# A change to a kernel

A Trainium2 kernel in raw Bass. Each change is traced through the code before it is run; then its result is given, and at the end why.

## The inputs

From the reference program:

~~~python
kernel_name = 'mk_xattn_seq_d4_seqx_r4_5b8101'
~~~

The reference program's inputs, by name, type and shape:

~~~text
x: float32 [32, 128, 256]
ctx_1024: float32 [32, 128, 256]
mask_SxS2_ik0: int32 [128, 128]
mask_Bx1x1xS2_if1: int32 [32, 1, 1, 128]
L0_xattn_Wq1: float32 [16, 256, 16]
L0_xattn_Wk1: float32 [16, 256, 16]
L0_xattn_Wv1: float32 [16, 256, 16]
L0_xattn_Wq2: float32 [16, 256, 16]
L0_xattn_Wk2: float32 [16, 256, 16]
L0_xattn_Wv2: float32 [16, 256, 16]
L0_xattn_ln1_g: float32 [256]
L0_xattn_ln1_b: float32 [256]
L0_xattn_ln2_g: float32 [256]
L0_xattn_ln2_b: float32 [256]
L0_xattn_ln3_g: float32 [256]
L0_xattn_ln3_b: float32 [256]
L0_xattn_fc1_w: float32 [256, 256]
L0_xattn_fc1_b: float32 [256]
L0_xattn_fc2_w: float32 [256, 256]
L0_xattn_fc2_b: float32 [256]
L1_xattn_self_wq: float32 [256, 256]
L1_xattn_self_bq: float32 [256]
L1_xattn_self_wk: float32 [256, 256]
L1_xattn_self_bk: float32 [256]
L1_xattn_self_wv: float32 [256, 256]
L1_xattn_self_bv: float32 [256]
L1_xattn_self_wo: float32 [256, 256]
L1_xattn_self_bo: float32 [256]
L1_xattn_cross_wq: float32 [256, 256]
L1_xattn_cross_bq: float32 [256]
L1_xattn_cross_wk: float32 [256, 256]
L1_xattn_cross_bk: float32 [256]
L1_xattn_cross_wv: float32 [256, 256]
L1_xattn_cross_bv: float32 [256]
L1_xattn_cross_wo: float32 [256, 256]
L1_xattn_cross_bo: float32 [256]
L1_xattn_ff_w1: float32 [256, 1024]
L1_xattn_ff_b1: float32 [1024]
L1_xattn_ff_w2: float32 [1024, 256]
L1_xattn_ff_b2: float32 [256]
L1_xattn_n1_g: float32 [256]
L1_xattn_n1_b: float32 [256]
L1_xattn_n2_g: float32 [256]
L1_xattn_n2_b: float32 [256]
L1_xattn_n3_g: float32 [256]
L1_xattn_n3_b: float32 [256]
L2_xattn_Wq: float32 [256, 1024]
L2_xattn_bq: float32 [1024]
L2_xattn_Wk: float32 [256, 1024]
L2_xattn_bk: float32 [1024]
L2_xattn_Wv: float32 [256, 1024]
L2_xattn_bv: float32 [1024]
L2_xattn_Wo: float32 [1024, 256]
L2_xattn_bo: float32 [256]
L2_xattn_gamma: float32 [256]
L2_xattn_beta: float32 [256]
L3_xattn_W_qkv: float32 [768, 256]
L3_xattn_b_qkv: float32 [768]
L3_xattn_W_o: float32 [256, 256]
L3_xattn_b_o: float32 [256]
L3_xattn_ln_gamma: float32 [256]
L3_xattn_ln_beta: float32 [256]
~~~

## The kernel

This version passes the check below. Parts that the changes do not touch are left out, as marked.

~~~python
from contextlib import ExitStack
import numpy as np
import concourse.bass as bass
from concourse import mybir
ALU = mybir.AluOpType
ACT = mybir.ActivationFunctionType
AX_X = mybir.AxisListType.X
F32 = mybir.dt.float32
F32R = mybir.dt.float32r
BF16 = mybir.dt.bfloat16
I32 = mybir.dt.int32
P = 128
BATCH, SEQ, D, HEADS = 32, 128, 256, 16
# ... lines 14 to 16 left out
STREAMS = 4
ROUNDS = BATCH // STREAMS
ATTS = 6
HU = HEADS // 2
# ... lines 21 to 23 left out
WIDE = 4
MASKED_BY_LENGTH = (0, 1)
# ... lines 26 to 30 left out
COLUMN_BIASES = [("f0", FF0), ("q2", D), ("k2", D), ("q3", D), ("k3", D), ("f1", FF1),
# ... lines 32 to 47 left out
CB_AT, CB_COLS = offsets(COLUMN_BIASES, lambda n: n // P)
ROW_AT, ROW_COLS = offsets(ROWS)
CONSTS = [("ident", P), ("causal", P), ("khead", 4), ("qhead", HU), ("iota", P)]
C_AT, C_COLS = offsets(CONSTS)
LN_OF = {("att", 0): "ln0", ("att", 1): "ln1", ("ff", 1): "lnf", ("att", 2): "ln2", ("att", 3): "ln3",
         ("ff", 3): "lnh", ("att", 4): "ln4", ("att", 5): "ln5"}
XT_AFTER = [None, ("att", 0), ("att", 1), ("ff", 1), ("att", 2), ("att", 3), ("ff", 3), ("att", 4)]
XT_FOR_ATT = [0, 1, 3, 4, 6, 7]
def make_order():
    extra = {}
# ... lines 58 to 65 stand in the diff
        2: [(3, 0, "E1"), (3, 1, "E2"), (3, 2, "E3"), (5, 0, "K"), (5, 1, "XT", 4), (6, 0, "Q"), (7, 0, "V")],
        3: [(3, 0, "E1"), (3, 1, "E2"), (3, 2, "E3"), (4, 1, "XT", 5), (4, 2, "F1", 0), (4, 2, "F1", 1), (5, 1, "F2"),
            (5, 2, "K", 0), (6, 0, "K", 1), (6, 1, "XT", 6), (6, 2, "Q", 0), (6, 2, "Q", 1), (7, 0, "V", 0),
            (7, 1, "V", 1)],
        4: [(3, 0, "E3"), (5, 0, "K"), (5, 1, "XT", 7), (6, 0, "Q"), (7, 0, "V")],
        5: [(3, 0, "E1"), (3, 1, "E2"), (3, 2, "E3")],
    }
    for s in range(STREAMS):
        for a, pieces in plan.items():
            for step, slot, kind, *c in pieces:
                b = a + (kind in ("K", "Q", "V", "L"))
                put(8 * a + 2 * s + step, slot, kind, *((s,) if kind in ("CT", "CM") else (c[0], s) if kind == "XT"
                    else (b, s, c[0] if c else 0)))
# ... lines 79 to 84 stand in the diff
        out += [("S", n + 1)] * live(n + 1)
        out += [("PV", n - 1, 0)] * live(n - 1)
        out += extra.pop((n, 1), [])
        out += [("PV", n - 1, 1)] * live(n - 1)
        out += extra.pop((n, 2), [])
# ... lines 90 to 95 stand in the diff
    return n // (2 * STREAMS), n // 2 % STREAMS, n % 2
# ... lines 97 to 106 stand in the diff
    return [(after[n[:2]], n[2]) for n in norms() if n[:2] in after], after
INDEX = {
    "tile": [it for it in ORDER if it[0] in BY_ACT | BY_DVE],
    "tile_act": [it for it in ORDER if it[0] in BY_ACT],
    "tile_dve": [it for it in ORDER if it[0] in BY_DVE],
    "unit": [it[1] for it in ORDER if it[0] == "S"],
    "half": [it[1:] for it in ORDER if it[0] == "PV"],
    "ctx": [it[1] for it in ORDER if it[0] == "PV" and it[2] == 1 and (it[1] % 2 == 1 or unit(it[1])[0] == WIDE)],
    "e1": [it[1:] for it in ORDER if it[0] == "E1"],
    "residual": [it[1:3] for it in ORDER if it[0] == "E1" and it[1] in (0, 1)],
    "norm": norms(),
    "xb": xb_pieces()[0],
    "length": [it[1:] for it in ORDER if it[0] == "L"],
    "k_narrow": [it[1:3] for it in ORDER if it[0] == "K" and it[1] != WIDE],
    "q_narrow": [it[1:3] for it in ORDER if it[0] == "Q" and it[1] != WIDE],
    "q0": [it[1:3] for it in ORDER if it[0] == "Q" and it[1] in MASKED_BY_LENGTH],
    "stream": list(range(STREAMS)),
    "wide": [n for n in range(UNITS) if unit(n)[0] == WIDE],
}
COUNT = {k: len(v) for k, v in INDEX.items()}
AT = {k: {key: i for i, key in enumerate(v)} for k, v in INDEX.items()}
XB_AFTER = xb_pieces()[1]
def build(nc, x, ctx_in, mask_ss, mask_bs, weights, col_bias, row_vec, consts, out):
    with ExitStack() as stack:
        def sb(name, shape, dt=F32):
            return stack.enter_context(nc.sbuf_tensor(name, shape, dt))
        def sem(name):
            return stack.enter_context(nc.semaphore(name))
        W = sb("W", [P, W_COLS])
# ... lines 136 to 148 stand in the diff
        x_in, c_in = per_stream("x_in", [P, D]), per_stream("c_in", [P, D])
        X, XB = per_stream("X", [P, D]), per_stream("XB", [P, D])
        XT, CT = per_stream("XT", [P, D]), per_stream("CT", [P, D])
        seen0, seen1 = per_stream("seen0_", [P, 1]), per_stream("seen1_", [P, 1])
        mask_rows_i, mask_rows_b = per_pair("mask_bs_i", [64, P], I32), per_pair("mask_bs_b", [64, P], BF16)
        mask_row = [slice(32 * (s % 2), 32 * (s % 2) + 1) for s in range(STREAMS)]
        mask_bs_i = [mask_rows_i[s // 2][mask_row[s], :] for s in range(STREAMS)]
        mask_bs_b = [mask_rows_b[s // 2][mask_row[s], :] for s in range(STREAMS)]
        def wide_and_parts(name, cols, parts):
            offset = nc.sbuf_base
            return sb(name, [P, cols]), [nc.alloc_sbuf_tensor_at(part, [P, n], F32R, offset=offset + 4 * at)[:, :]
                                         for part, at, n in parts]
        QT, KT, Qall, Qhigh, Qlow, Kspread = [], [], [], [], [], []
        for i in range(2):
            q, parts = wide_and_parts(f"QT{i}", 8 * P, [(f"Qhigh{i}_0", 0, D), (f"Qhigh{i}_1", D, D), (f"Qlow{i}", 2 * D, D)])
            QT, Qall, Qhigh, Qlow = QT + [q], Qall + [q[:, 3 * D:4 * D]], Qhigh + [parts[0:2]], Qlow + [parts[2]]
            k, parts = wide_and_parts(f"KT{i}", 2 * 8 * P, [(f"Kspread{i}_{u}", u * 8 * P, 8 * P) for u in range(2)])
            KT, Kspread = KT + [k], Kspread + [parts]
        Kall, Kparts = sb("Kall", [P, D]), [sb(f"Kparts{u}", [P, D]) for u in range(2)]
        V16, V64 = per_pair("V16_", [P, HEADS, 32]), per_pair("V64_", [P, HEADS * DK2])
        OT, O, OnT = per_pair("OT", [P, 8 * P]), per_pair("O", [P, D]), per_pair("OnT", [P, D])
        KTp, CmT = [v[:, 0:D] for v in V64], [v[:, D:2 * D] for v in V64]
        LB = [v[0:HU, 2 * D:2 * D + HU * P // 2].bitcast(BF16) for v in V64]
        q0 = per_pair("q0_", [P, 2, HU])
        rsum = per_pair("rsum", [P, HEADS])
        Pr = per_pair("Pr", [P, HU * P])
        PT = per_pair("PT", [P, 4 * P])
# ... lines 176 to 182 stand in the diff
        SC = [ps("SC0", 1024), ps("SC1", 1024)]
        OTp = ps("OTp", 512)
        M = [ps(f"M{i}", 512) for i in range(3)]
        w_in = {name: sem(f"w_{name}") for name, _ in WEIGHTS}
        rows_in, rows_late_in, cols_in, consts_in, masks_in = (sem("rows_in"), sem("rows_late_in"), sem("cols_in"),
                                                               sem("consts_in"), sem("masks_in"))
        m_loaded, mask_done = [sem(f"m_loaded{s}") for s in range(STREAMS)], sem("mask_done")
        x_loaded, c_loaded, stored = ([sem(f"x_loaded{s}") for s in range(STREAMS)],
                                      [sem(f"c_loaded{s}") for s in range(STREAMS)],
                                      [sem(f"stored{s}") for s in range(STREAMS)])
        ready_dve, ready_act = sem("ready_dve"), sem("ready_act")
        cols_scaled = sem("cols_scaled")
        scores = sem("scores")
        context = sem("context")
        tile_full = sem("tile_full")
        tile_act = sem("tile_act")
        tile_dve = sem("tile_dve")
        probs = sem("probs")
# ... lines 201 to 214 stand in the diff
        wide_sum, wide_rec, wide_norm = sem("wide_sum"), sem("wide_rec"), sem("wide_norm")
        def weight(name, k, a, b):
            n = dict(WEIGHTS)[name]
# ... lines 218 to 224 stand in the diff
            def wait_nth(s, kind, i):
                assert s in from_one
                eng.wait_ge(s, r * COUNT[kind] + (max(i + 1, 0) + 1))
# ... lines 228 to 238 stand in the diff
        @block.sync
        def _(sp):
            def load(r, s):
                sp.dma_start(x_in[s][:, :], x[r * STREAMS + s, :, :]).then_inc(x_loaded[s], 16)
                sp.dma_start(c_in[s][:, :], ctx_in[r * STREAMS + s, :, :]).then_inc(c_loaded[s], 16)
# ... lines 244 to 248 left out
            for s in range(STREAMS):
                sp.sem_inc(stored[s], 16)
            sp.dma_start(Pr[0][:, 0:C_COLS], consts[:, :]).then_inc(consts_in, 16)
            load(0, 0)
            for name in ("k0", "q0", "v0"):
# ... lines 254 to 257 left out
            sp.dma_start(RV[:, 0:early], row_vec[0:1, 0:early].to_broadcast([P, early])).then_inc(rows_in, 16)
            sp.dma_start(CB[:, :], col_bias[:, :]).then_inc(cols_in, 16)
# ... lines 260 to 262 left out
            sp.dma_start(RV[:, early:ROW_COLS],
                         row_vec[0:1, early:ROW_COLS].to_broadcast([P, ROW_COLS - early])).then_inc(rows_late_in, 16)
            for name, _n in WEIGHTS[8:]:
                load_weight(name)
            def store(r, s):
                value = sp.to_reg(r * COUNT["norm"] + (AT["norm"][("att", 5, s)] + 1))
                sp.wait_ge(consts_in, 16)
                sp.wait_ge(normed, value)
                sp.dma_start(out[r * STREAMS + s, :, :], X[s][:, :]).then_inc(stored[s], 16)
            with sp.Fori(1, ROUNDS) as r:
                for s in range(STREAMS):
                    value = sp.to_reg((r - 1) * STREAMS + (s + 1))
                    sp.wait_ge(consts_in, 16)
                    sp.wait_ge(cm_done, value)
# ... lines 277 to 284 left out
        def _(pe):
            pe.wait_ge(ready_act, 1)
            pe.wait_ge(ready_dve, 1)
            with pe.Fori(0, ROUNDS) as r:
                wait, wait_nth = waiter(pe, r)
                def free_tile(it):
                    i = AT["tile"][it]
                    if i >= len(M):
                        old = INDEX["tile"][i - len(M)]
                        if old[0] in BY_ACT:
                            wait(tile_act, "tile_act", old)
                        else:
                            wait(tile_dve, "tile_dve", old)
                    else:
                        wait_nth(tile_act, "tile_act", -1)
                        wait_nth(tile_dve, "tile_dve", -1)
# ... lines 301 to 320 left out
                for it in ORDER:
# ... lines 322 to 324 left out
                    if kind == "XT":
# ... lines 326 to 329 left out
                        else:
                            wait(normed, "norm", (*XT_AFTER[j], s))
                            src = X[s]
                        turn(tile_of(it), src, KC).then_inc(tile_full, 1)
                    elif kind == "CT":
                        s = it[1]
                        pe.wait_ge(c_loaded[s], r * 16 + 16)
                        turn(tile_of(it), c_in[s], KC).then_inc(tile_full, 1)
                    elif kind == "CM":
                        s = it[1]
                        wait(cm_done, "stream", s)
                        turn(tile_of(it), O[s % 2], KC).then_inc(tile_full, 1)
                    elif kind in ("K", "V"):
                        _, a, s, c = it
                        if a in (0, 2):
                            wait(tile_act, "tile_act", ("XT", XT_FOR_ATT[a], s))
                            src = XT[s]
                        elif a == 1:
                            wait(tile_act, "tile_act", ("CM", s))
                            src = CmT[s % 2]
                        else:
                            wait(tile_act, "tile_act", ("CT", s))
# ... lines 352 to 356 left out
                    elif kind == "Q":
                        _, a, s, c = it
                        wait(tile_act, "tile_act", ("XT", XT_FOR_ATT[a], s))
                        by_weight(it, f"q{a}", XT[s], 4 if a == WIDE else 2, 4 * c)
                    elif kind == "L":
                        _, a, s, c = it
                        wait(q0_done, "q0", (a, s))
                        wait(tile_dve, "tile_dve", ("K", a, s, 0))
                        pe.matmul(tile_of(it)[0:HU, 0:P], q0[s % 2][:, c, :], KTp[s % 2][:, c * P:(c + 1) * P],
                                  start=True, stop=True).then_inc(tile_full, 1)
                    elif kind == "S":
                        n = it[1]
                        a, s, c = unit(n)
                        wait_nth(probs, "unit", n - 2)
                        q, k, sc = QT[s % 2], KT[s % 2], SC[c]
                        if a == WIDE:
                            wait(tile_act, "tile_act", ("Q", a, s, c))
                            wait(tile_dve, "tile_dve", ("K", a, s, c))
                            for j in range(HU):
                                rows, cols = 64 * (j % 2), (4 * c + j // 2) * P
                                at = (4 * (j % 2) + j // 2) * P
                                last = pe.matmul(sc[:, at:at + P], q[rows:rows + 64, cols:cols + P],
                                                 k[rows:rows + 64, cols:cols + P], start=True, stop=True,
                                                 skip_group_check=True)
                            last.then_inc(scores, 1)
# ... lines 382 to 389 stand in the diff
                            rows = slice(64 * u, 64 * u + 64)
                            parts = Kspread[s % 2][u]
                            terms = [(Qhigh[s % 2][u][:, c * P:(c + 1) * P], parts[:, c * 512:(c + 1) * 512]),
                                     (Qlow[s % 2][rows, c * P:(c + 1) * P], parts[rows, c * 512:(c + 1) * 512])]
                            heads = lambda mask: mask.unsqueeze(1).to_broadcast([mask.shape[0], 4, P])
                            if a == 0:
                                terms.append((ident_b[:, :], heads(causal_b[:, :])))
                            if a in MASKED_BY_LENGTH:
                                terms.append((ones_b[0:HU, :], LB[c][:, u * 512:(u + 1) * 512]))
                            if a == 2:
                                terms.append((ident_b[:, :], heads(mask_ss_b[:, :])))
                            if a == 3:
                                wait(mask_done, "stream", s)
                                terms.append((ones_b[mask_row[s], :], heads(mask_bs_b[s])))
                            last = product(sc[:, u * 512:(u + 1) * 512], *zip(*terms))
                        last.then_inc(scores, 1)
                    elif kind == "T":
                        _, n, u = it
                        if unit(n)[0] == WIDE:
                            wait(wide_norm, "wide", n)
                        else:
                            wait(probs, "unit", n)
                        turn(tile_of(it), Pr[n % 2][:, u * 512:(u + 1) * 512], 4).then_inc(tile_full, 1)
                    elif kind == "PV":
                        _, n, u = it
                        a, s, c = unit(n)
                        wait(tile_act, "tile_act", ("T", n, u))
                        if c == 0 and u == 0 or a == WIDE:
                            if n == 0:
                                wait_nth(context_out, "ctx", -1)
                            else:
                                before = [m for m in INDEX["ctx"] if m < n][-1]
                                wait(context_out, "ctx", before)
                        if n % 2 == 0 and u == 0 or a == WIDE:
                            wait(tile_dve, "tile_dve", ("V", a, s, c if a == WIDE else 0))
# ... lines 425 to 437 left out
                    elif kind == "E1":
                        _, a, s, _c = it
                        wait(context_out, "ctx", 8 * a + 2 * s + 1)
                        turn(tile_of(it), OT[s % 2], 4).then_inc(tile_full, 1)
                    elif kind == "E2":
                        _, a, s, _c = it
                        wait(tile_dve, "tile_dve", ("E1", a, s, 0))
                        turn(tile_of(it), O[s % 2], KC).then_inc(tile_full, 1)
                    elif kind == "E3":
                        _, a, s, _c = it
                        if a == WIDE:
                            wait(context_out, "ctx", 8 * a + 2 * s + 1)
                            by_tokens(it, f"o{a}", OT[s % 2], D, chunks=HEADS * DK2 // P)
                        else:
                            wait(tile_act, "tile_act", ("E2", a, s, 0))
                            by_tokens(it, f"o{a}", OnT[s % 2], D)
                    elif kind == "F1":
                        _, a, s, c = it
                        wait(tile_act, "tile_act", ("XT", 2 if a == 1 else 5, s))
# ... lines 457 to 460 left out
                    elif kind == "F2":
                        _, a, s, _c = it
                        wait(tile_act, "tile_act", ("F1", a, s, 0 if a == 1 else 1))
                        by_tokens(it, "g0" if a == 1 else "g1", QT[s % 2], D, chunks=(FF0 if a == 1 else FF1) // P)
        @block.scalar
        def _(act):
# ... lines 467 to 470 left out
            act.sem_inc(tile_act, 1)
            act.sem_inc(probs, 1)
            act.sem_inc(context_out, 1)
# ... lines 474 to 476 left out
            with act.Fori(0, ROUNDS) as r:
                wait, wait_nth = waiter(act, r)
                for it in ORDER:
# ... lines 480 to 482 left out
                    if kind == "XT":
                        s = it[2]
                        act.activation(XT[s][:, :], tile_of(it)[:, 0:D], ACT.Copy).then_inc(tile_act, 1)
                    elif kind == "CT":
                        act.activation(CT[it[1]][:, :], tile_of(it)[:, 0:D], ACT.Copy).then_inc(tile_act, 1)
                    elif kind == "CM":
                        act.activation(CmT[it[1] % 2], tile_of(it)[:, 0:D], ACT.Copy).then_inc(tile_act, 1)
                    elif kind == "E2":
                        act.activation(OnT[it[2] % 2][:, :], tile_of(it)[:, 0:D], ACT.Copy).then_inc(tile_act, 1)
                    elif kind == "Q":
                        _, a, s, c = it
                        scale = float(width(a)) ** -0.5
                        if a == WIDE:
# ... lines 496 to 500 left out
                            last.then_inc(tile_act, 1)
# ... lines 502 to 510 left out
                        last.then_inc(tile_act, 1)
                        wait(tile_act, "tile_act", it)
# ... lines 513 to 520 left out
                    elif kind == "F1":
                        _, a, s, c = it
# ... lines 523 to 527 left out
                        last.then_inc(tile_act, 1)
                    elif kind == "A":
# ... lines 530 to 534 left out
                        last.then_inc(probs, 1)
                    elif kind == "T":
                        act.activation(PT[it[2]][:, :], tile_of(it)[:, :], ACT.Copy).then_inc(tile_act, 1)
                    elif kind == "PV" and it[2] == 1 and it[1] in AT["ctx"]:
                        n = it[1]
                        a, s, c = unit(n)
                        wait(context, "half", (n, 1))
                        if a == WIDE:
                            for e in range(4):
                                b = CB_AT[f"v{a}"] + 4 * c + e
                                last = act.activation(OT[s % 2][:, (4 * c + e) * P:(4 * c + e + 1) * P],
                                                      OTp[:, e * P:(e + 1) * P], ACT.Identity, bias=CB[:, b:b + 1])
                        else:
                            last = act.activation(OT[s % 2][:, 0:512], OTp[:, :], ACT.Copy)
                        last.then_inc(context_out, 1)
        @block.vector
        def _(dve):
            dve.wait_ge(consts_in, 16)
            for dst, name, rows, n in ((khead, "khead", P, 4), (qhead, "qhead", P, HU), (iota, "iota", HU, P)):
                dve.tensor_copy(dst[:, :], Pr[0][0:rows, C_AT[name]:C_AT[name] + n])
            dve.wait_ge(ready_act, 1)
            dve.memset(ones_b[:, :], 1.0)
            dve.memset(half[:, :], -0.5)
            dve.wait_ge(masks_in, 16)
            dve.tensor_scalar(mask_ss_b[:, :], PT[0][:, 0:P].bitcast(I32), 0.0, -BIG, ALU.is_equal, ALU.mult)
            for i in range(2):
                dve.memset(V16[i][:, :, DK:DK + 1], 1.0)
# ... lines 562 to 567 stand in the diff
                if name[0] == "q":
                    b = CB[:, CB_AT[name]:CB_AT[name] + n // P]
                    last = dve.tensor_scalar(b, b, float(width(int(name[1]))) ** -0.5, None, ALU.mult)
            last.then_inc(cols_scaled, 1)
            with dve.Fori(0, ROUNDS) as r:
                wait, wait_nth = waiter(dve, r)
                def norm(what, a, s):
                    key, y = (what, a, s), O[s % 2]
                    name = LN_OF[(what, a)]
                    dve.bn_stats(stats[:, :], y[:, :]).then_inc(stats_done, 1)
                    value = dve.to_reg(r * COUNT["norm"] + (AT["norm"][key] + 1))
                    dve.wait_ge(rows_in, 16)
                    dve.wait_ge(stats_done, value)
                    dve.bn_aggr(mv[:, :], stats[:, :]).then_inc(var_done, 1)
                    wait(var_done, "norm", key)
                    i = AT["norm"][key] % 2
# ... lines 584 to 600 stand in the diff
                                          apply_absolute_value=True).then_inc(abs0, 1)
                        wait(abs0, "stream", s)
                        dve.tensor_scalar(seen0[s][:, :], absmax[:, :], 0.0, None, ALU.is_gt).then_inc(seen0_done, 1)
# ... lines 604 to 630 stand in the diff
                        last.then_inc(k_high, 1)
                        wait(k_high, "k_narrow", (a, s))
                        for u in range(2):
# ... lines 634 to 656 stand in the diff
                        else:
                            src = tile_of(it)[:, 0:D].rearrange("p (h d) -> p h d", d=DK)
                            dst = V16[s % 2][:, :, 0:DK]
                            if a in (0, 1):
                                last = dve.tensor_copy(dst, src)
                            else:
                                if a == 2 and s == 0:
                                    dve.wait_ge(rows_late_in, 16)
                                last = dve.tensor_tensor(dst, src, row(f"v{a}").rearrange("p (h d) -> p h d", d=DK),
                                                         ALU.add)
                        last.then_inc(tile_dve, 1)
# ... lines 668 to 687 stand in the diff
                        i = n % 2
                        dve.tensor_reduce(nmax[i][:, :], SC[i][:, :].rearrange("p (h t) -> p h t", t=P), AX_X, ALU.max,
                                          negate=True).then_inc(maxima, 1)
                    elif kind == "A" and unit(it[1])[0] == WIDE:
                        n = it[1]
                        i = n % 2
                        wait(probs, "unit", n)
                        dve.tensor_reduce(wsum[i][:, :], Pr[i][:, :].rearrange("p (h t) -> p h t", t=P), AX_X,
                                          ALU.add).then_inc(wide_sum, 1)
                        wait(wide_sum, "wide", n)
                        dve.reciprocal(wrec[i][:, :], wsum[i][:, :]).then_inc(wide_rec, 1)
                    elif kind == "E1":
                        _, a, s, _c = it
# ... lines 701 to 706 stand in the diff
                            if a == 0:
                                wait(seen0_done, "stream", s)
                            else:
                                wait(seen1_done, "stream", s)
                            dve.tensor_scalar(rec[:, :], rec[:, :], (seen0, seen1)[a][s][:, 0:1], None,
                                              ALU.mult).then_inc(recip_masked, 1)
                            wait(recip_masked, "residual", (a, s))
# ... lines 714 to 743 stand in the diff
                                                     in1=XB[s][:, :], op0=ALU.mult, op1=ALU.add).then_inc(tile_dve, 1)
# ... lines 745 to 757 stand in the diff
                    key = (what, a, s)
                    i = AT["norm"][key] % 2
                    wait(eps_done, "norm", key)
                    pool.tensor_tensor(rstd[i][:, :], rstd[i][:, :], half[:, :], ALU.pow).then_inc(rstd_done, 1)
                    if (what, a) not in XB_AFTER:
                        return
                    name = XB_AFTER[(what, a)]
                    wait(normed, "norm", key)
                    if name == "g0":
                        pool.tensor_tensor(XB[s][:, :], row("g0"), seen0[s][:, 0:1].to_broadcast([P, D]),
                                           ALU.mult).then_inc(xb_half, 1)
                        wait(xb_half, "stream", s)
                        pool.tensor_tensor(XB[s][:, :], XB[s][:, :], X[s][:, :], ALU.add).then_inc(xb_done, 1)
                    else:
                        if name == "o2" and s == 0:
                            pool.wait_ge(rows_late_in, 16)
                        pool.tensor_tensor(XB[s][:, :], X[s][:, :], row(name), ALU.add).then_inc(xb_done, 1)
                for it in ORDER:
                    kind = it[0]
                    if kind == "A" and unit(it[1])[0] == WIDE:
                        n = it[1]
                        i = n % 2
                        wait(wide_rec, "wide", n)
                        p = Pr[i][:, :].rearrange("p (h t) -> p h t", t=P)
                        pool.tensor_tensor(p, p, wrec[i][:, :].unsqueeze(2).to_broadcast([P, HU, P]),
                                           ALU.mult).then_inc(wide_norm, 1)
# ... lines 784 to 790 stand in the diff
                        after_norm("att", it[1], it[2])
                    elif kind == "F2":
                        after_norm("ff", it[1], it[2])
def shape_constants():
    c = np.zeros((P, C_COLS), np.float32)
    p = np.arange(P)[:, None]
    t = np.arange(P)[None, :]
    c[:, C_AT["ident"]:][:, :P] = p == t
    c[:, C_AT["causal"]:][:, :P] = np.where(t > p, -BIG, 0.0)
    c[:, C_AT["khead"]:][:, :4] = p % 64 // DK == np.arange(4)[None, :]
    c[:, C_AT["qhead"]:][:, :HU] = p // DK == np.arange(HU)[None, :]
    c[:, C_AT["iota"]:][:, :P] = t
    return c
def kernel(**inputs):
# ... lines 805 to 810 left out
    w = {
        "q0": heads_last(v[L0 + "Wq1"]), "k0": heads_last(v[L0 + "Wk1"]), "v0": heads_last(v[L0 + "Wv1"]),
# ... lines 813 to 847 left out
~~~

## The check

Each version is built for the chip and then run in the instruction-level simulator with its race detector on. The run must end, and the outputs must be finite and agree with the reference within bounds. A version can fail by a data race, a semaphore race, a deadlock, NaN or inf, wrong values, a read of memory that it has not written, or a refusal by the build. The simulator fills memory that was never written with NaN and refuses most reads of bytes that still belong to an earlier tile.

## Change 1, to the kernel above

~~~diff
--- before.py
+++ after.py
@@ -58,8 +58,8 @@
     def put(step, slot, *item):
         extra.setdefault((step, slot), []).append(item)
     plan = {
-        -1: [(4, 0, "XT", 0), (4, 0, "CT"), (5, 0, "K"), (5, 1, "Q"), (6, 0, "L", 0), (6, 2, "L", 1), (7, 0, "V")],
-        0: [(3, 0, "E1"), (4, 0, "XT", 1), (4, 0, "CM"), (5, 0, "K"), (5, 1, "Q"), (6, 0, "L", 0), (6, 2, "L", 1),
+        -1: [(4, 0, "XT", 0), (4, 0, "CT"), (5, 0, "K"), (5, 1, "Q"), (6, 1, "L", 0), (7, 1, "L", 1), (7, 0, "V")],
+        0: [(3, 0, "E1"), (4, 0, "XT", 1), (4, 0, "CM"), (5, 0, "K"), (5, 1, "Q"), (6, 1, "L", 0), (7, 1, "L", 1),
             (7, 0, "V")],
         1: [(3, 0, "E1"), (4, 0, "XT", 2), (4, 2, "F1", 0), (5, 0, "F2"), (6, 0, "XT", 3), (6, 1, "K"), (6, 2, "Q"),
             (7, 0, "V")],
@@ -79,6 +79,7 @@
     out = []
     for n in range(-4, UNITS + 4):
         live = lambda m: 0 <= m < UNITS
+        out.append(("STEP", n))
         out += [("T", n - 1, 0), ("T", n - 1, 1)] * live(n - 1)
         out += extra.pop((n, 0), [])
         out += [("A", n)] * live(n)
@@ -90,6 +91,28 @@
     assert not extra, extra
     return out
 ORDER = make_order()
+def is_norm(it):
+    return it[0] == "E1" and it[1] in (0, 1) or it[0] in ("E3", "F2")
+def make_dve_order():
+    def in_turn(rest):
+        norms = [it for it, _ in rest if is_norm(it)]
+        others = [r for r in rest if not is_norm(r[0])]
+        first = [(norms[0], "rest"), *others, (norms[0], "end")] if norms else others
+        return first + [(it, part) for it in norms[1:] for part in ("rest", "end")]
+    out, rest = [], []
+    for it in ORDER:
+        kind = it[0]
+        if kind == "STEP":
+            out, rest = out + in_turn(rest), []
+        elif kind == "S":
+            out, rest = out + [(it, "first")] + in_turn(rest), []
+        elif kind == "A":
+            rest.append((it, "rest"))
+        else:
+            out.append((it, "first"))
+            rest.append((it, "rest"))
+    return out + in_turn(rest)
+DVE_ORDER = make_dve_order()
 BY_ACT = {"T", "XT", "CT", "CM", "Q", "E2", "F1"}
 BY_DVE = {"K", "V", "L", "E1", "E3", "F2"}
 def unit(n):
@@ -97,10 +120,8 @@
 def norms():
     out = []
     for it in ORDER:
-        if it[0] == "E1" and it[1] in (0, 1) or it[0] == "E3":
-            out.append(("att", it[1], it[2]))
-        elif it[0] == "F2":
-            out.append(("ff", it[1], it[2]))
+        if is_norm(it):
+            out.append(("ff" if it[0] == "F2" else "att", it[1], it[2]))
     return out
 def xb_pieces():
     after = {("ff", 1): "o2", ("att", 2): "o3", ("ff", 3): "o4", ("att", 4): "o5", ("att", 1): "g0", ("att", 3): "g1"}
@@ -136,13 +157,13 @@
         RV = sb("RV", [P, ROW_COLS])
         CB = sb("CB", [P, CB_COLS])
         ident = sb("ident", [P, P])
+        half = sb("half", [P, 1])
         ident_b = sb("ident_b", [P, P], BF16)
         causal_b = sb("causal_b", [P, P], BF16)
         khead = sb("khead", [P, 4])
         qhead = sb("qhead", [P, HU])
         iota = sb("iota", [HU, P])
         ones_b = sb("ones_b", [64, P], BF16)
-        half = sb("half", [P, 1])
         mask_ss_b = sb("mask_ss_b", [P, P], BF16)
         per_stream = lambda name, shape, dt=F32: [sb(f"{name}{s}", shape, dt) for s in range(STREAMS)]
         per_pair = lambda name, shape, dt=F32: [sb(f"{name}{i}", shape, dt) for i in range(2)]
@@ -176,7 +197,7 @@
         nmax = per_pair("nmax", [P, HU])
         wsum, wrec = per_pair("wsum", [P, HU]), per_pair("wrec", [P, HU])
         stats, mv, rstd, xc = sb("stats", [P, 6]), sb("mv", [P, 2]), per_pair("rstd", [P, 1]), sb("xc", [P, D])
-        ne, cnt, crec, lval, lrow = (sb("ne", [HU, P]), sb("cnt", [HU, 1]), sb("crec", [HU, 1]), sb("lval", [HU, 1]),
+        ne, cnt, crec, lval, lrow = (per_pair("ne", [HU, P]), sb("cnt", [HU, 1]), sb("crec", [HU, 1]), sb("lval", [HU, 1]),
                                      sb("lrow", [HU, P], BF16))
         absmax = sb("absmax", [P, 1])
         ps = lambda name, n: stack.enter_context(nc.psum_tensor(name, [P, n], F32))
@@ -201,14 +222,13 @@
         context_out = sem("context_out")
         maxima = sem("maxima")
         q_high, q_low, q_twice = sem("q_high"), sem("q_low"), sem("q_twice")
-        k_all, k_high, k_low, k_spread0, k_spread1 = (sem("k_all"), sem("k_high"), sem("k_low"),
-                                                      sem("k_spread0"), sem("k_spread1"))
+        k_high, k_low, k_spread = sem("k_high"), sem("k_low"), sem("k_spread")
         q0_done = sem("q0_done")
         len_cnt, len_rec, len_val, len_row, len_mask = (sem("len_cnt"), sem("len_rec"),
                                                                 sem("len_val"), sem("len_row"), sem("len_mask"))
         recip_done, recip_masked = sem("recip_done"), sem("recip_masked")
-        summed, stats_done, var_done, eps_done, centred, normed = (sem("summed"), sem("stats_done"), sem("var_done"),
-                                                         sem("eps_done"), sem("centred"), sem("normed"))
+        summed, stats_done, var_done, eps_done, centred, normed = (
+            sem("summed"), sem("stats_done"), sem("var_done"), sem("eps_done"), sem("centred"), sem("normed"))
         rstd_done, xb_half, xb_done = sem("rstd_done"), sem("xb_half"), sem("xb_done")
         abs0, seen0_done, abs1, seen1_done, cm_done = (sem("abs0"), sem("seen0_done"), sem("abs1"), sem("seen1_done"),
                                                        sem("cm_done"))
@@ -218,7 +238,7 @@
             return W[:, W_AT[name] + k * n + a:W_AT[name] + k * n + b]
         def row(name, n=D, at=0):
             return RV[:, ROW_AT[name] + at:ROW_AT[name] + at + n]
-        from_one = (tile_act, probs, context_out, tile_dve, k_spread1)
+        from_one = (tile_act, probs, context_out, tile_dve, k_low, k_spread, len_mask)
         def waiter(eng, r):
             def wait(s, kind, key):
                 eng.wait_ge(s, r * COUNT[kind] + (AT[kind][key] + 1 + (s in from_one)))
@@ -228,11 +248,6 @@
             return wait, wait_nth
         def tile_of(it):
             return M[AT["tile"][it] % len(M)]
-        def spread(eng, s, u):
-            return eng.tensor_tensor(Kspread[s % 2][u].rearrange("p (c e t) -> p c e t", e=4, t=P),
-                                     Kparts[u][:, :].rearrange("p (c t) -> p c t", t=P).unsqueeze(2)
-                                     .to_broadcast([P, 2, 4, P]),
-                                     khead[:, :].unsqueeze(1).unsqueeze(3).to_broadcast([P, 2, 4, P]), ALU.mult)
         def width(a):
             return DK2 if a == WIDE else DK
         block = stack.enter_context(nc.Block())
@@ -382,8 +397,7 @@
                             continue
                         wait(q_low, "q_narrow", (a, s))
                         wait(q_twice, "q_narrow", (a, s))
-                        wait(k_spread0, "k_narrow", (a, s))
-                        wait(k_spread1, "k_narrow", (a, s))
+                        wait(k_spread, "k_narrow", (a, s))
                         if a in MASKED_BY_LENGTH:
                             wait(len_mask, "length", (a, s, c))
                         for u in range(2):
@@ -562,6 +576,7 @@
                 last = dve.memset(V16[i][:, :, DK + 1:32], 0.0)
             last.then_inc(ready_dve, 1)
             dve.sem_inc(tile_dve, 1)
+            dve.sem_inc(k_low, 1)
             dve.wait_ge(rows_in, 16)
             dve.wait_ge(cols_in, 16)
             for name, n in COLUMN_BIASES:
@@ -584,17 +599,42 @@
                     dve.tensor_scalar(rstd[i][:, :], mv[:, 1:2], EPS, None, ALU.add).then_inc(eps_done, 1)
                     dve.scalar_tensor_tensor(out=xc[:, :], in0=y[:, :], scalar=mv[:, 0:1], in1=row(name + "g"),
                                              op0=ALU.subtract, op1=ALU.mult).then_inc(centred, 1)
+                def norm_end(what, a, s):
+                    key, i = (what, a, s), AT["norm"][(what, a, s)] % 2
+                    name = LN_OF[(what, a)]
                     wait(centred, "norm", key)
                     wait(rstd_done, "norm", key)
                     if (what, a) == ("att", 0):
                         dve.wait_ge(stored[s], r * 16 + 16)
                     dve.scalar_tensor_tensor(out=X[s][:, :], in0=xc[:, :], scalar=rstd[i][:, 0:1],
                                              in1=row(name + "b"), op0=ALU.mult, op1=ALU.add).then_inc(normed, 1)
-                for it in ORDER:
+                def e1_rest(it):
+                    _, a, s, _c = it
+                    wait(tile_dve, "tile_dve", it)
+                    dve.tensor_tensor(O[s % 2][:, :], O[s % 2][:, :], (x_in if a == 0 else X)[s][:, :],
+                                      ALU.add).then_inc(summed, 1)
+                    wait(summed, "residual", (a, s))
+                    norm("att", a, s)
+                def mask_context(s):
+                    wait(normed, "norm", ("att", 0, s))
+                    dve.tensor_reduce(absmax[:, :], X[s][:, :], AX_X, ALU.max,
+                                      apply_absolute_value=True).then_inc(abs1, 1)
+                    wait(abs1, "stream", s)
+                    dve.tensor_scalar(seen1[s][:, :], absmax[:, :], 0.0, None, ALU.is_gt).then_inc(seen1_done, 1)
+                    wait(seen1_done, "stream", s)
+                    dve.wait_ge(c_loaded[s], r * 16 + 16)
+                    dve.tensor_scalar(O[s % 2][:, :], c_in[s][:, :], seen1[s][:, 0:1], None,
+                                      ALU.mult).then_inc(cm_done, 1)
+                for it, part in DVE_ORDER:
                     kind = it[0]
-                    if kind in BY_DVE:
+                    if kind in BY_DVE and part == "first":
                         wait(tile_full, "tile", it)
-                    if kind == "XT" and it[1] == 0:
+                    if part == "end":
+                        norm_end("ff" if kind == "F2" else "att", it[1], it[2])
+                        if kind == "E1" and it[1] == 0:
+                            mask_context(it[2])
+                        continue
+                    if kind == "XT" and it[1] == 0 and part == "rest":
                         s = it[2]
                         dve.wait_ge(x_loaded[s], r * 16 + 16)
                         dve.tensor_reduce(absmax[:, :], x_in[s][:, :], AX_X, ALU.max,
@@ -604,27 +644,31 @@
                         dve.wait_ge(m_loaded[s], r * 16 + 16)
                         dve.tensor_scalar(mask_bs_b[s], mask_bs_i[s], 0.0, -BIG, ALU.is_equal,
                                           ALU.mult).then_inc(mask_done, 1)
-                    elif kind == "K":
+                    elif kind == "K" and it[1] == WIDE and part == "first":
                         _, a, s, c = it
                         t = tile_of(it)
-                        if a == WIDE:
-                            b = CB_AT[f"k{a}"] + 4 * c
-                            last = dve.tensor_tensor(KT[s % 2][:, c * 512:(c + 1) * 512].rearrange("p (j t) -> p j t", t=P),
-                                                     t[:, :].rearrange("p (j t) -> p j t", t=P),
-                                                     CB[:, b:b + 4].unsqueeze(2).to_broadcast([P, 4, P]), ALU.add)
+                        b = CB_AT[f"k{a}"] + 4 * c
+                        last = dve.tensor_tensor(KT[s % 2][:, c * 512:(c + 1) * 512].rearrange("p (j t) -> p j t", t=P),
+                                                 t[:, :].rearrange("p (j t) -> p j t", t=P),
+                                                 CB[:, b:b + 4].unsqueeze(2).to_broadcast([P, 4, P]), ALU.add)
+                        last.then_inc(tile_dve, 1)
+                    elif kind == "K" and it[1] != WIDE:
+                        _, a, s, c = it
+                        t = tile_of(it)
+                        k = KTp[s % 2] if a in (0, 1) else Kall[:, :]
+                        if part == "first":
+                            if a in (0, 1):
+                                last = dve.tensor_copy(k, t[:, 0:D])
+                            else:
+                                wait_nth(k_low, "k_narrow", AT["k_narrow"][(a, s)] - 1)
+                                b = CB_AT[f"k{a}"]
+                                last = dve.tensor_tensor(k.rearrange("p (j t) -> p j t", t=P),
+                                                         t[:, 0:D].rearrange("p (j t) -> p j t", t=P),
+                                                         CB[:, b:b + 2].unsqueeze(2).to_broadcast([P, 2, P]), ALU.add)
                             last.then_inc(tile_dve, 1)
                             continue
-                        if a in (0, 1):
-                            k = KTp[s % 2]
-                            dve.tensor_copy(k, t[:, 0:D]).then_inc(tile_dve, 1)
-                        else:
-                            k, b = Kall[:, :], CB_AT[f"k{a}"]
-                            dve.tensor_tensor(k.rearrange("p (j t) -> p j t", t=P),
-                                              t[:, 0:D].rearrange("p (j t) -> p j t", t=P),
-                                              CB[:, b:b + 2].unsqueeze(2).to_broadcast([P, 2, P]),
-                                              ALU.add).then_inc(tile_dve, 1)
                         wait(tile_dve, "tile_dve", it)
-                        wait_nth(k_spread1, "k_narrow", AT["k_narrow"][(a, s)] - 1)
+                        wait_nth(k_spread, "k_narrow", AT["k_narrow"][(a, s)] - 1)
                         own, other = (slice(0, 64), slice(64, P)), (slice(64, P), slice(0, 64))
                         for u in range(2):
                             last = dve.tensor_copy(Kparts[u][own[u], :].bitcast(F32R), k[own[u], :])
@@ -634,23 +678,22 @@
                             last = dve.tensor_tensor(Kparts[u][other[u], :].bitcast(F32R), k[own[u], :],
                                                      Kparts[u][own[u], :], ALU.subtract)
                         last.then_inc(k_low, 1)
-                        wait(k_low, "k_narrow", (a, s))
-                        spread(dve, s, 0).then_inc(k_spread0, 1)
-                    elif kind == "Q" and it[1] != WIDE:
+                    elif kind == "Q" and it[1] in MASKED_BY_LENGTH and part == "first":
                         _, a, s, c = it
                         wait(tile_act, "tile_act", it)
                         first = Qall[s % 2].rearrange("p (c t) -> p c t", t=P)[:, :, 0:1]
-                        if a in MASKED_BY_LENGTH:
-                            dve.tensor_tensor(q0[s % 2][:, :, :], first.to_broadcast([P, 2, HU]),
-                                              qhead[:, :].unsqueeze(1).to_broadcast([P, 2, HU]),
-                                              ALU.mult).then_inc(q0_done, 1)
+                        dve.tensor_tensor(q0[s % 2][:, :, :], first.to_broadcast([P, 2, HU]),
+                                          qhead[:, :].unsqueeze(1).to_broadcast([P, 2, HU]),
+                                          ALU.mult).then_inc(q0_done, 1)
+                    elif kind == "Q" and it[1] != WIDE and part == "rest":
+                        _, a, s, c = it
                         wait(q_high, "q_narrow", (a, s))
                         for u in range(2):
                             rows = slice(64 * u, 64 * u + 64)
                             last = dve.tensor_tensor(Qlow[s % 2][rows, :], Qall[s % 2][rows, :],
                                                      Qhigh[s % 2][u][rows, :].bitcast(F32), ALU.subtract)
                         last.then_inc(q_low, 1)
-                    elif kind == "V":
+                    elif kind == "V" and part == "first":
                         _, a, s, c = it
                         if a == WIDE:
                             last = dve.tensor_copy(V64[s % 2][:, 512 * c:512 * (c + 1)], tile_of(it)[:, :])
@@ -668,20 +711,20 @@
                     elif kind == "L":
                         _, a, s, c = it
                         key = (a, s, c)
-                        dve.tensor_scalar(ne[:, :], tile_of(it)[0:HU, 0:P], 0.0, None, ALU.not_equal).then_inc(tile_dve, 1)
+                        if part == "first":
+                            dve.tensor_scalar(ne[c][:, :], tile_of(it)[0:HU, 0:P], 0.0, None,
+                                              ALU.not_equal).then_inc(tile_dve, 1)
+                            continue
                         wait(tile_dve, "tile_dve", it)
-                        dve.tensor_reduce(cnt[:, :], ne[:, :], AX_X, ALU.add).then_inc(len_cnt, 1)
+                        dve.tensor_reduce(cnt[:, :], ne[c][:, :], AX_X, ALU.add).then_inc(len_cnt, 1)
                         wait(len_cnt, "length", key)
                         dve.reciprocal(crec[:, :], cnt[:, :]).then_inc(len_rec, 1)
                         wait(len_rec, "length", key)
                         dve.tensor_scalar(lval[:, :], crec[:, :], cnt[:, 0:1], -BIG, ALU.mult, ALU.mult).then_inc(len_val, 1)
                         wait(len_val, "length", key)
+                        wait_nth(len_mask, "length", AT["length"][key] - 1)
                         dve.tensor_scalar(lrow[:, :], iota[:, :], cnt[:, 0:1], lval[:, 0:1], ALU.is_ge,
                                           ALU.mult).then_inc(len_row, 1)
-                        wait(len_row, "length", key)
-                        dve.tensor_tensor(LB[c].rearrange("p (h t) -> p h t", t=P),
-                                          ident[0:HU, 0:HU].unsqueeze(2).to_broadcast([HU, HU, P]),
-                                          lrow[:, :].unsqueeze(1).to_broadcast([HU, HU, P]), ALU.mult).then_inc(len_mask, 1)
                     elif kind == "S":
                         n = it[1]
                         wait(scores, "unit", n)
@@ -701,6 +744,10 @@
                         t = tile_of(it)[:, :].rearrange("p (h d) -> p h d", d=32)
                         rec = rsum[s % 2]
                         key = (a, s, 0)
+                        if part == "rest":
+                            if a in (0, 1):
+                                e1_rest(it)
+                            continue
                         dve.reciprocal(rec[:, :].unsqueeze(2), t[:, :, DK:DK + 1]).then_inc(recip_done, 1)
                         wait(recip_done, "e1", key)
                         if a in (0, 1):
@@ -714,30 +761,20 @@
                         dve.tensor_tensor(O[s % 2][:, :].rearrange("p (h d) -> p h d", d=DK), t[:, :, 0:DK],
                                           rec[:, :].unsqueeze(2).to_broadcast([P, HEADS, DK]), ALU.mult)\
                            .then_inc(tile_dve, 1)
-                        if a in (0, 1):
-                            wait(tile_dve, "tile_dve", it)
-                            dve.tensor_tensor(O[s % 2][:, :], O[s % 2][:, :], (x_in if a == 0 else X)[s][:, :],
-                                              ALU.add).then_inc(summed, 1)
-                            wait(summed, "residual", (a, s))
-                            norm("att", a, s)
-                        if a == 0:
-                            wait(normed, "norm", ("att", 0, s))
-                            dve.tensor_reduce(absmax[:, :], X[s][:, :], AX_X, ALU.max,
-                                              apply_absolute_value=True).then_inc(abs1, 1)
-                            wait(abs1, "stream", s)
-                            dve.tensor_scalar(seen1[s][:, :], absmax[:, :], 0.0, None, ALU.is_gt).then_inc(seen1_done, 1)
-                            wait(seen1_done, "stream", s)
-                            dve.wait_ge(c_loaded[s], r * 16 + 16)
-                            dve.tensor_scalar(O[s % 2][:, :], c_in[s][:, :], seen1[s][:, 0:1], None,
-                                              ALU.mult).then_inc(cm_done, 1)
                     elif kind == "E3":
                         _, a, s, _c = it
+                        if part == "rest":
+                            wait(tile_dve, "tile_dve", it)
+                            norm("att", a, s)
+                            continue
                         wait(xb_done, "xb", (f"o{a}", s))
                         dve.tensor_tensor(O[s % 2][:, :], tile_of(it)[:, 0:D], XB[s][:, :], ALU.add).then_inc(tile_dve, 1)
-                        wait(tile_dve, "tile_dve", it)
-                        norm("att", a, s)
                     elif kind == "F2":
                         _, a, s, _c = it
+                        if part == "rest":
+                            wait(tile_dve, "tile_dve", it)
+                            norm("ff", a, s)
+                            continue
                         wait(xb_done, "xb", ("g0" if a == 1 else "g1", s))
                         if a == 1:
                             dve.scalar_tensor_tensor(out=O[s % 2][:, :], in0=tile_of(it)[:, 0:D], scalar=seen0[s][:, 0:1],
@@ -745,13 +782,12 @@
                         else:
                             dve.tensor_tensor(O[s % 2][:, :], tile_of(it)[:, 0:D], XB[s][:, :],
                                               ALU.add).then_inc(tile_dve, 1)
-                        wait(tile_dve, "tile_dve", it)
-                        norm("ff", a, s)
         @block.gpsimd
         def _(pool):
             pool.wait_ge(ready_dve, 1)
             pool.wait_ge(rows_in, 16)
-            pool.sem_inc(k_spread1, 1)
+            pool.sem_inc(k_spread, 1)
+            pool.sem_inc(len_mask, 1)
             with pool.Fori(0, ROUNDS) as r:
                 wait, wait_nth = waiter(pool, r)
                 def after_norm(what, a, s):
@@ -784,7 +820,18 @@
                     elif kind == "K" and it[1] != WIDE:
                         _, a, s, c = it
                         wait(k_low, "k_narrow", (a, s))
-                        spread(pool, s, 1).then_inc(k_spread1, 1)
+                        for u in range(2):
+                            last = pool.tensor_tensor(
+                                Kspread[s % 2][u].rearrange("p (c e t) -> p c e t", e=4, t=P),
+                                Kparts[u][:, :].rearrange("p (c t) -> p c t", t=P).unsqueeze(2).to_broadcast([P, 2, 4, P]),
+                                khead[:, :].unsqueeze(1).unsqueeze(3).to_broadcast([P, 2, 4, P]), ALU.mult)
+                        last.then_inc(k_spread, 1)
+                    elif kind == "L":
+                        _, a, s, c = it
+                        wait(len_row, "length", (a, s, c))
+                        pool.tensor_tensor(LB[c].rearrange("p (h t) -> p h t", t=P),
+                                           ident[0:HU, 0:HU].unsqueeze(2).to_broadcast([HU, HU, P]),
+                                           lrow[:, :].unsqueeze(1).to_broadcast([HU, HU, P]), ALU.mult).then_inc(len_mask, 1)
                     elif kind == "E1" and it[1] in (0, 1):
                         after_norm("att", it[1], it[2])
                     elif kind == "E3":
~~~

### Trace

1. The diff, hunk by hunk.
- Plan: ("L", c=0) moves to slot (6,1), ("L", c=1) to (7,1).
- `make_order` adds ("STEP", n) markers.
- `is_norm`, `make_dve_order`: VectorE items split into "first", "rest", "end".
- `norms()` rewritten, same keys.
- `half` allocated earlier; `ne` becomes a pair.
- `k_all`, `k_spread0/1` replaced by `k_spread`; `from_one` gains `k_low`, `k_spread`, `len_mask`.
- `spread` removed; TensorE S waits on `k_spread` only.
- `dve.sem_inc(k_low, 1)`; `norm_end`, `e1_rest`, `mask_context` split out.
- K, Q, V, L, E1, E3, F2 branches split by part.
- GpSimd pre-increments `k_spread`, `len_mask`, does both spreads and the write of `LB[c]`.

2. Order inside a step n: STEP, T, T, slot 0, A(n), S(n+1), PV, slot 1, PV, slot 2. "rest" is flushed after S "first" and at the next STEP. The S branch has no part test, but S is queued only as "first"; A only as "rest". Each increments once. The lines where TensorE and ScalarE test `kind in BY_...` are left out; STEP is in neither set, so INDEX is unchanged by it.

3. Pre-increments. `k_low`, `k_spread` and `len_mask` start at 1 and are in `from_one`, so `wait` asks index+2 in round 0. First K: `wait_nth(k_spread, ..., -1)` asks `0 + (0 + 1)` = 1, met by `pool.sem_inc`. Round 1 asks COUNT+1, the last spread of round 0. Counts agree.

4. `tile_dve` order. Every increment now sits in a "first" part, and firsts keep ORDER order, so the counts match `INDEX["tile_dve"]`. Norm "rest" and "end" keep their relative order in `in_turn`, each end before the next norm's rest, so `xc`, `mv` and `stats` are not overlapped and `normed` counts in `norms()` order.

5. New L steps. For attention b = a+1, stream s, the step is 8a+2s+6 for c=0 and 8a+2s+7 for c=1, both slot 1. The unit using them is n = 8b+2s+c; S(n) is emitted in step n−1: 8a+2s+7 for c=0, 8a+2s+8 for c=1. L first is in slot 1, L rest at the following STEP, GpSimd then writes `LB[c]`, and S waits `len_mask`. TensorE has issued L before that S, so no cycle. V is at slot (7,0), before L1, fine for M rotation.

6. `LB[c]` is `V64[c][0:HU, 512:1024]` as bf16, shared by all streams. Is GpSimd's overwrite ordered after the previous reader? `LB[0]` for (b,s) is written after step 8b+2s−2 slot 1; the previous reader is S(8b+2s−2), emitted in step 8b+2s−3. Chain: VectorE waits `scores` for that S in its "first", later does L rest, increments `len_row`, GpSimd waits `len_row`. Ordered. `LB[1]`: previous reader S(8b+2s−1) in step 8b+2s−2, L1 in step 8b+2s−1, the same chain. `lrow` is guarded by `wait_nth(len_mask, ..., AT-1)`. `cnt` is rewritten by the next L rest's reduce, whose earlier reader is the `lrow` instruction on VectorE. Before the change `wait(len_row, ...)` stood on VectorE after it; that wait moved to GpSimd. The next `tensor_reduce(cnt...)` comes after `wait(tile_dve, it)` only, and the wait on `len_mask` is placed after it. Step 7 tests this.

7. Write-after-read on `cnt` within VectorE. The `tile_dve` increment waited on belongs to the next L's "first", an instruction issued after the `lrow` instruction. The Trainium skill's PSUM page states the VectorE queue is strict FIFO; a later instruction's completion, waited on, closes the hazard. L0 rest is at STEP 8a+2s+7, L1 first in slot 1 of that step, so the waited instruction is indeed later. `ne[c]`: its reduce is followed by `wait(len_cnt)`. Closed.

8. `ident` read by GpSimd: `pool.wait_ge(ready_dve, 1)`, and VectorE waited `ready_act` before incrementing; `len_row` also carries it. SBUF operands only, start partition 0, legal for GpSimd.

9. `Kall`: first for a≥2 waits `k_low` of the previous K. Previous K rest must be earlier in VectorE order: K's are two steps apart, so yes. `KTp[s%2]` for a in (0,1): the previous reader on VectorE is the K rest of stream s−2, whose `k_low` wait left VectorE; later VectorE instructions are waited on in between (`k_high` of stream s−1). TensorE's L1 read of `KTp[s%2]` at step 8a+2s+7; the next write is K of s+2 at 8a+2s+9 slot 0, after `wait(tile_full)` on a later matmul. Closed.

10. `Kspread[s%2]` write by GpSimd against S of stream s−2. K(b,s) is at step 8b+2s−3 slot 0 for b=0,1,3,5; S(8b+2s−3), the last reader, is emitted in step 8b+2s−4, and VectorE waited its `scores` before K rest. For b=2, K at (6,1) is later still. `KT` wide writes in "first" keep their place.

11. `XT`(1)/`CM` for a=0: E1 at step 2s+3 slot 0; rest, end and `mask_context` flush after S(2s+4) first in the same step. TensorE's S(2s+4) needs nothing from that norm. XT and CM at (4,0) follow. No cycle.

12. Same-flush dependences. Plan 2: E3 at (3,2), its norm runs at STEP +4; XT4 at (5,1). Plan 3: E3 (3,2), XT5 (4,1), F1 (4,2), F2 (5,1), norm at STEP +6, XT6 (6,1). Plan 1: F2 (5,0), flush in step 5, XT3 (6,0). Plan 4: E3 (3,0), XT7 (5,1). All after the norm end.

13. GpSimd order against VectorE order. GpSimd walks ORDER; `in_turn` moves the first norm's rest ahead and its end behind the others. Plan 1, step 8+2s+5 = 8+2(s+1)+3: slot 0 holds F2(1,s) then E1(1,s+1), two norms. GpSimd: after_norm(ff): eps, rstd, waits `normed`, then E1's. VectorE: rest, others, end, rest, end. Consistent. Do others wait on GpSimd work behind a `normed` wait? K rest waits the previous `k_spread`, L rest the previous `len_mask`, both earlier items. Step 8+2s+3 with s=0 (step 11): slot 0 has K(1,3) (plan 0, step 6+5), then E1(1,0). GpSimd order: spread K(1,3) needs `k_low`, from K rest, in others, before end. Fine. A wide: `wide_rec` given in others; GpSimd's norm in slot 0 precedes A, waits `normed`, given at end, and A rest waits only `probs` and its own `wide_sum`. Wide E3(4,s) at step 35+2s; `probs` of A(n) needs S(n) and maxima, emitted earlier. No cycle.

14. Delayed reads of `O[s%2]` and `X`. The norm reads `O` up to one flush later. Next writer of that `O` is stream s+2's E1, at least four steps on, or F2 of the same stream after its norm; after the norm of attention 0 it is `mask_context` in the same flush, behind its wait on `normed`, and in attention 4, which has no E1, it can be E3 of stream s+2. Plan 3: F2(3,s) at (5,1), rest at STEP +6; E1(3,s+2) at +7. Plan 2/3 E3 first reads `XB` after `xb_done`: ("o3") comes from after_norm(att,2), long before. Q rest: `Qlow` written at a flush before S; b=2 Q at (6,2), rest at STEP +7, S in step +7 waits `q_low`. XT rest: `absmax` shared with `mask_context`, whose last read is followed by `wait(seen1_done)`; XT's read `seen0` has no wait, but is followed by waited later instructions before the next reduce (`normed`).

15. `half` moved: this shifts `sbuf_base` little; `ne` adds 512 bytes per partition. The total cannot be formed, since W_COLS is left out.

16. Weighing. No certain fault was found. The riskiest access is GpSimd's write of `LB[c]` inside `V64`, closed by `wait(len_row, ...)` after VectorE's `scores` wait; next come same-engine write-after-read on `cnt`, `absmax` and `KTp`, and SBUF space. The forecast is a pass, with a data race the likeliest alternative.

Verdict before the run: it passes the check (chance of passing: 62 in 100).

### Result

The version passed the check.

## Why change 1 passed

A near version failed with a data race:

~~~text
RaceCondition: Single-core race (core 0)
WRITE(Kall) without proper synchronization with prior op READ(Kall) which is DVE instruction #344, but this WRITE is only synchronized with DVE instructions through #343.
Prior Instruction I-6868 : DVE TensorTensor wait:S[k_high]>=R[DVE_tmp_6862] out=[dt.float32r@Kparts0_set+16384:[[256, 64], [1, 256]]] in=[dt.float32@Kall_set:[[256, 64], [1, 256]], dt.float32@Kparts0_set:[[256, 64], [1, 256]]] op=AluOpType.subtract 
[cut]
~~~

From that version to this one:

~~~diff
--- before.py
+++ after.py
@@ -239,5 +239,5 @@
         def row(name, n=D, at=0):
             return RV[:, ROW_AT[name] + at:ROW_AT[name] + at + n]
-        from_one = (tile_act, probs, context_out, tile_dve, k_spread, len_mask)
+        from_one = (tile_act, probs, context_out, tile_dve, k_low, k_spread, len_mask)
         def waiter(eng, r):
             def wait(s, kind, key):
@@ -577,4 +577,5 @@
             last.then_inc(ready_dve, 1)
             dve.sem_inc(tile_dve, 1)
+            dve.sem_inc(k_low, 1)
             dve.wait_ge(rows_in, 16)
             dve.wait_ge(cols_in, 16)
@@ -610,10 +611,9 @@
                 def e1_rest(it):
                     _, a, s, _c = it
-                    if a in (0, 1):
-                        wait(tile_dve, "tile_dve", it)
-                        dve.tensor_tensor(O[s % 2][:, :], O[s % 2][:, :], (x_in if a == 0 else X)[s][:, :],
-                                          ALU.add).then_inc(summed, 1)
-                        wait(summed, "residual", (a, s))
-                        norm("att", a, s)
+                    wait(tile_dve, "tile_dve", it)
+                    dve.tensor_tensor(O[s % 2][:, :], O[s % 2][:, :], (x_in if a == 0 else X)[s][:, :],
+                                      ALU.add).then_inc(summed, 1)
+                    wait(summed, "residual", (a, s))
+                    norm("att", a, s)
                 def mask_context(s):
                     wait(normed, "norm", ("att", 0, s))
@@ -661,4 +661,5 @@
                                 last = dve.tensor_copy(k, t[:, 0:D])
                             else:
+                                wait_nth(k_low, "k_narrow", AT["k_narrow"][(a, s)] - 1)
                                 b = CB_AT[f"k{a}"]
                                 last = dve.tensor_tensor(k.rearrange("p (j t) -> p j t", t=P),
@@ -745,5 +746,6 @@
                         key = (a, s, 0)
                         if part == "rest":
-                            e1_rest(it)
+                            if a in (0, 1):
+                                e1_rest(it)
                             continue
                         dve.reciprocal(rec[:, :].unsqueeze(2), t[:, :, DK:DK + 1]).then_inc(recip_done, 1)
~~~

The weakest place is `Kall`, one buffer shared by every narrow K with a ≥ 2. In the passing kernel, `wait(k_low, "k_narrow", (a, s))` stood on VectorE right after the subtracts that read `Kall`. The change drops it there together with VectorE's half of the spread; GpSimd already had the same wait. Without a new wait, VectorE does not in every case wait for its own read to finish before the next K "first" overwrites `Kall`.

The near version's message shows this: "WRITE(Kall)" against a prior DVE `subtract` into `Kparts0`, instruction #344, with the write synchronized only through #343. The writer is cut from the message; it is likely the bias-add `tensor_tensor` in the next K "first", the only printed write to `Kall`.

The message shows that queue order alone does not count: a write after a read on VectorE is ordered only if a wait covers the read or a later compute instruction of that engine, or an explicit drain stands between. The Trainium skill's page "VectorE: DVE Perf Modes" states a same-engine data hazard only for read-after-write, so whether this pair does harm on a chip is not shown here.

The closing line is `wait_nth(k_low, "k_narrow", AT["k_narrow"][(a, s)] - 1)`. `wait_nth` asserts `s in from_one`, so `k_low` joins that tuple, and `dve.sem_inc(k_low, 1)` keeps GpSimd's `wait(k_low, ...)` count right. For the K at index i of `k_narrow` the wait asks i+1 plus the round offset: the previous K's subtracts.

The trace in hindsight. Step 9 named the deciding line, the `k_low` wait before writing `Kall`, but tested only its liveness; step 16 ranked `LB[c]` riskiest and omitted `Kall`. Step 9's "K's are two steps apart" is false at one place: K(2,3) is at step 20 slot 1 and K(3,0) at step 21 slot 0. The rest of K(2,3) is flushed at STEP 21, just before that "first", so the order still holds.

Step 14 is false in part. "stream s+2's E1, at least four steps on": `O[s%2]` written by E3(2,s) at step 19+2s is, for s ≥ 2, next written by E1(3,s−2) at step 27+2(s−2) = 23+2s, four steps; but F2(3,s) at 29+2s precedes E1(3,s+2) at 31+2s, two steps, as the step itself then shows. Its `normed` covers `absmax` only before `mask_context`: no norm lies between XT(0,0) and XT(0,1), where the waits of K(0,0)'s rest do the work.

Step 13 has slot 0 of step 11 the wrong way round. The plan loop runs over s outermost, so E1(1,0) stands before K(1,3), and GpSimd waits `normed` before that spread. There is still no cycle, since of GpSimd's work the rest of K(1,3) waits only for the previous `k_spread`.

Step 15 rested on left-out `W_COLS`; step 2 on left-out tests of `kind`. The pass settles space, and, for the simulator only, the `cnt`, `absmax`, `KTp` doubts.

To carry over. When a wait that followed an engine's read is taken off that engine, find the next write to that shared buffer on the same engine and check that a waited increment comes from the read or a later compute instruction of that engine, or that an explicit drain stands between.
